# Folding the packed last block's two half-products into the layer-1 table rows with ScalarE and GpSimd instead of VectorE

A Trainium2 kernel in Tile, reviewed for correctness before it was run.

## The reference

~~~python
import numpy as np
import jax
import jax.numpy as jnp
def _softmax(x, axis=-1):
    return jax.nn.softmax(x, axis=axis)
def _gelu(x):
    return jax.nn.gelu(x, approximate=True)
def _silu(x):
    return jax.nn.silu(x)
def _sigmoid(x):
    return jax.nn.sigmoid(x)
def _layernorm(x, axis=-1, eps=1e-05):
    m = jnp.mean(x, axis=axis, keepdims=True)
    v = jnp.var(x, axis=axis, keepdims=True)
    return (x - m) / jnp.sqrt(v + eps)
def _scatter_add(tgt, idx, src, axis=0):
    return tgt.at[idx].add(src)
def _segment_sum(src, seg, n):
    return jax.ops.segment_sum(src, seg, n)
kernel_name = 'mk_gnn_resnorm_d1_gnn_r16_4ca5b6'
def setup_inputs(seed: int=0):
    np.random.seed(seed)
    _w = jnp.asarray
    def _rec_inputs():
        import jax
        import jax.numpy as jnp
        _gk = jax.random.key(seed)
        x = -0.0002221 + 1 * jax.random.normal(jax.random.fold_in(_gk, 1), (3125, 768), jnp.float32)
        _s = jax.random.randint(jax.random.fold_in(_gk, 2), (25000,), 0, 3125, jnp.int32)
        _d = jax.random.randint(jax.random.fold_in(_gk, 3), (25000,), 0, 3125, jnp.int32)
        _loop = jnp.arange(3125, dtype=jnp.int32)
        src = jnp.concatenate([_s, _d, _loop])
        dst = jnp.concatenate([_d, _s, _loop])
        _o = jnp.argsort(dst, stable=True)
        src = src[_o]
        dst = dst[_o]
        edge_type_3 = jax.random.randint(jax.random.fold_in(_gk, 12), (53125,), 0, 3, jnp.int32)
        return (x, src, dst, edge_type_3)
    x, src, dst, edge_type_3 = _rec_inputs()
    def _L0_gnn_setup():
        import jax, jax.numpy as jnp
        import numpy as np
        NEG_SLOPE = 0.2
        EPS = 1e-16
        N_NODES = 2048
        N_EDGES = 10000
        DIM = 768
        HEADS1 = 4
        OUT1 = DIM // HEADS1
        HEADS2 = 1
        OUT2 = DIM
        N_REL = 3
        def rgat_conv(x, W, q, k, b, src, dst, etype, heads, out_ch, n_nodes):
            xr = jnp.einsum('nd,rdf->rnf', x, W)
            oi = xr[etype, dst]
            oj = xr[etype, src]
            qi = oi @ q
            kj = oj @ k
            alpha = jax.nn.leaky_relu(qi + kj, NEG_SLOPE)
            m = jax.ops.segment_max(alpha, dst, num_segments=n_nodes)
            e = jnp.exp(alpha - m[dst])
            z = jax.ops.segment_sum(e, dst, num_segments=n_nodes)
            a = e / (z[dst] + EPS)
            msg = (a[:, :, None] * oj.reshape(-1, heads, out_ch)).reshape(-1, heads * out_ch)
            out = jax.ops.segment_sum(msg, dst, num_segments=n_nodes)
            return out + b
        key = jax.random.key(seed)
        ks = jax.random.split(key, 12)
        s = 0.02
        return {'x': jax.random.normal(ks[0], (N_NODES, DIM), dtype=jnp.float32), 'edge_index': jax.random.randint(ks[1], (2, N_EDGES), 0, N_NODES, dtype=jnp.int64), 'edge_type': jax.random.randint(ks[2], (N_EDGES,), 0, N_REL, dtype=jnp.int64), 'W1': jax.random.normal(ks[3], (N_REL, DIM, HEADS1 * OUT1), dtype=jnp.float32) * s, 'q1': jax.random.normal(ks[4], (HEADS1 * OUT1, HEADS1), dtype=jnp.float32) * s, 'k1': jax.random.normal(ks[5], (HEADS1 * OUT1, HEADS1), dtype=jnp.float32) * s, 'b1': jnp.zeros((HEADS1 * OUT1,), dtype=jnp.float32), 'W2': jax.random.normal(ks[6], (N_REL, DIM, HEADS2 * OUT2), dtype=jnp.float32) * s, 'q2': jax.random.normal(ks[7], (HEADS2 * OUT2, HEADS2), dtype=jnp.float32) * s, 'k2': jax.random.normal(ks[8], (HEADS2 * OUT2, HEADS2), dtype=jnp.float32) * s, 'b2': jnp.zeros((HEADS2 * OUT2,), dtype=jnp.float32)}
    _L0_gnn_all = _L0_gnn_setup()
    _L0_gnn_in = {k: v for k, v in _L0_gnn_all.items() if k in ('W1', 'q1', 'k1', 'b1', 'W2', 'q2', 'k2', 'b2')}
    del _L0_gnn_all
    return {'x': x, 'src': src, 'dst': dst, 'edge_type_3': edge_type_3, 'L0_gnn_W1': _L0_gnn_in['W1'], 'L0_gnn_q1': _L0_gnn_in['q1'], 'L0_gnn_k1': _L0_gnn_in['k1'], 'L0_gnn_b1': _L0_gnn_in['b1'], 'L0_gnn_W2': _L0_gnn_in['W2'], 'L0_gnn_q2': _L0_gnn_in['q2'], 'L0_gnn_k2': _L0_gnn_in['k2'], 'L0_gnn_b2': _L0_gnn_in['b2']}
def reference(x, src, dst, edge_type_3, L0_gnn_W1, L0_gnn_q1, L0_gnn_k1, L0_gnn_b1, L0_gnn_W2, L0_gnn_q2, L0_gnn_k2, L0_gnn_b2):
    import jax
    import jax.numpy as jnp
    def _L0_gnn_ref(x, edge_index, edge_type, W1, q1, k1, b1, W2, q2, k2, b2):
        import jax, jax.numpy as jnp
        import numpy as np
        NEG_SLOPE = 0.2
        EPS = 1e-16
        N_NODES = 2048
        N_EDGES = 10000
        DIM = 768
        HEADS1 = 4
        OUT1 = DIM // HEADS1
        HEADS2 = 1
        OUT2 = DIM
        N_REL = 3
        def rgat_conv(x, W, q, k, b, src, dst, etype, heads, out_ch, n_nodes):
            xr = jnp.einsum('nd,rdf->rnf', x, W)
            oi = xr[etype, dst]
            oj = xr[etype, src]
            qi = oi @ q
            kj = oj @ k
            alpha = jax.nn.leaky_relu(qi + kj, NEG_SLOPE)
            m = jax.ops.segment_max(alpha, dst, num_segments=n_nodes)
            e = jnp.exp(alpha - m[dst])
            z = jax.ops.segment_sum(e, dst, num_segments=n_nodes)
            a = e / (z[dst] + EPS)
            msg = (a[:, :, None] * oj.reshape(-1, heads, out_ch)).reshape(-1, heads * out_ch)
            out = jax.ops.segment_sum(msg, dst, num_segments=n_nodes)
            return out + b
        src, dst = (edge_index[0], edge_index[1])
        n = x.shape[0]
        h = rgat_conv(x, W1, q1, k1, b1, src, dst, edge_type, HEADS1, OUT1, n)
        h = jax.nn.elu(h)
        out = rgat_conv(h, W2, q2, k2, b2, src, dst, edge_type, HEADS2, OUT2, n)
        return out
    edge_index = jnp.stack([src, dst])
    x = _layernorm(x + _L0_gnn_ref(x, edge_index, edge_type_3, L0_gnn_W1, L0_gnn_q1, L0_gnn_k1, L0_gnn_b1, L0_gnn_W2, L0_gnn_q2, L0_gnn_k2, L0_gnn_b2), axis=-1)
    return x
_drawn_inputs = setup_inputs
def setup_inputs(seed=0):
    import zlib
    import numpy as np
    out = dict(_drawn_inputs(seed))
    spreads = {'L0_gnn_b1': (0.0, 0.1), 'L0_gnn_b2': (0.0, 0.1)}
    factors = {'L0_gnn_W1': 2.93, 'L0_gnn_q1': 8.0, 'L0_gnn_k1': 8.0, 'L0_gnn_q2': 8.0, 'L0_gnn_k2': 8.0}
    for name, (base, spread) in spreads.items():
        noise = np.random.default_rng([zlib.crc32(name.encode()), seed]).standard_normal(out[name].shape)
        drawn = base * np.exp(spread * noise) if base else spread * noise
        out[name] = jnp.asarray(drawn.astype(out[name].dtype))
    for name, factor in factors.items():
        out[name] = (out[name] * factor).astype(out[name].dtype)
    return out
~~~

## The kernel before

This version passed the check below.

Parts that the change does not touch are left out, as marked.

~~~python
from bisect import bisect_right
from contextlib import ExitStack
import concourse.bass as bass
import concourse.tile as tile
from concourse import mybir
from concourse._compat import with_exitstack
from concourse.masks import make_identity
F32 = mybir.dt.float32
F32R = mybir.dt.float32r
F16 = mybir.dt.float16
BF = mybir.dt.bfloat16
I32 = mybir.dt.int32
AF = mybir.ActivationFunctionType
ALU = mybir.AluOpType
AX = mybir.AxisListType
ENG = mybir.EngineType
PSUM = bass.MemoryType.PSUM
DRAM = bass.MemoryType.DRAM
P = 128
NEG_SLOPE = 0.2
EPS = 1e-16
LN_EPS = 1e-5
BIG = float(2**100)
NOWHERE = 1 << 13
REACH = 64
assert 2 * REACH == P
GRP = 8
# ... lines 28 to 50 left out
SL = 17
CAP = SL * P
SLF = 14
FRONT = 256
BACK = CAP + P + 256
WINDOW = ((0,), (0,), (0,), (0, 1), (0, 1), (1,), (1,), (1,), (1, 2), (1, 2), (2,), (2,), (2, 3), (2, 3), (3,), (3,),
          (3,))
NARROW = ((0,), (0, 1), (0, 1), (1, 2), (1, 2), (2,), (2, 3), (3,), (3, 4), (3, 4), (4, 5), (4, 5), (5, 6), (5, 6),
          (6, 7), (6, 7), (7,))
WHOLE = 2
CUT = 8
STEPS2 = {"first": (8.4, 9, 9.05, 11.3, 11.35, 17.4),
# ... lines 63 to 69 left out
          "busy": ((0.3, 40), (9.02, 12)),
          "copy": 0.1,
          "tail": 1,
          "move": 3.3,
# ... lines 74 to 97 left out
):
    nc = tc.nc
    N, D = x.shape
    R = layers[0]["W"].shape[0]
    E = src.shape[0]
    NB = (N + P - 1) // P
    NP = NB * P
    DT = D // P
    HALF = D // 2
# ... lines 107 to 109 left out
    EP = 125
    ET = E // EP
    assert EP * ET == E and D % P == 0 and H1 == 4 and l2["H"] == 1 and R == 3
    RW = D + 4
    HW = RW // 2
    EARLY = 6
    GB = NB - 4
    NX = 14
    CW = F1 + 1
    LL = FRONT + E + BACK
    NK = (NB - 1) * SL + SLF
    V, S, G, T = nc.vector, nc.scalar, nc.gpsimd, Counted(nc.tensor)
    OOB = float(1 << 20)
    dram = ctx.enter_context(tc.tile_pool(name="fdram", bufs=1, space=DRAM))
    keep = ctx.enter_context(tc.tile_pool(name="keep", bufs=1))
    first_rows = {0: 0, 1: 1, 2: 2}
    ed_d = dram.tile([4, LL], F32, name="ed_d")
    dr_d = dram.tile([1, LL], BF, name="dr_d")
    tab1 = dram.tile([NP * R, RW], F32, name="ftab1")
    tab2 = dram.tile([NP * R, RW], F32, name="ftab2")
    xb_d = dram.tile([NP + P, D], F32, name="xb_d")
    q1_d = dram.tile([NP + P, H1 * R * 3], BF, name="q1_d")
    w2_d = dram.tile([R * DT * P, 2 * D], F32, name="w2_d")
    ident = keep.tile([P, P], F32, name="fident")
    make_identity(nc, ident)
    row = keep.tile([P, P], F32, name="frow")
    G.iota(row, pattern=[[1, P]], base=0, channel_multiplier=0, allow_small_or_imprecise_dtypes=True)
    col = keep.tile([P, 1], F32, name="fcol")
    G.iota(col, pattern=[[0, 1]], base=0, channel_multiplier=1, allow_small_or_imprecise_dtypes=True)
    rel3 = keep.tile([P, R, 3], F32, name="rel3")
    for r in range(R):
        V.memset(rel3[:, r, :], float(r))
    starts = keep.tile([1, 3, 32], I32, name="starts")
    V.memset(starts, 0)
    n_all = keep.tile([P, NB + 1], F32, name="n_all")
    V.memset(n_all, 0.0)
    s_all = keep.tile([P, NB + 1], F32, name="s_all")
    V.memset(s_all, 0.0)
    cols = keep.tile([P, NB + 1], F32, name="cols")
    V.tensor_copy(cols[:, 0:1], col)
    bad = keep.tile([1, 2], F32, name="bad")
    oidx = keep.tile([P, 1], I32, name="oidx")
    flag = keep.tile([1, 1], I32, name="flag")
    ridx = keep.tile([P, NB, SL], I32, name="ridx")
    rfirst = keep.tile([P, len(first_rows), SL], I32, name="rfirst")
    dl = keep.tile([P, NB, SL], F32, name="fdl")
    rel = keep.tile([P, NB, SL], F32, name="rel")
    pall = keep.tile([P, NB, SL, H1], F32, name="pall")
    q2f = keep.tile([P, NB, R], F32, name="q2f")
    wkq2 = keep.tile([P, DT, 2 * R], F32, name="wkq2")
    WA, WB = 2 * RW, RW + H1 * R
    PIECES1 = [(0, i * HW, HW) for i in range(4)] + [(1, 0, HW), (1, HW, WB - HW)]
    PIECES2 = [(i * HW, min(HW, 2 * (D + R) - i * HW)) for i in range(4)]
    K2, Q2 = (0, 4, 1), (2, 3, 5)
    def split3(to, q, work, shape):
        c = work.tile(shape, F32, name="c3", bufs=2)
# ... lines 166 to 168 left out
        c2 = work.tile(shape, F32, name="c3", bufs=2)
        V.tensor_sub(c2, c, to[1])
        V.tensor_copy(to[2], c2)
    class Buffers:
        def __init__(self, more):
# ... lines 174 to 177 left out
            self.waiting.append(("x", 2))
            self.rows = [t[:, :D] for t in share] + more
            self.spare = list(range(6)) + [7] + list(range(len(share), len(self.rows)))
            self.at = {}
            self.go()
# ... lines 183 to 187 left out
        def go(self):
            while self.waiting and (self.spare or self.waiting[0][0] == "x"):
                kind, i = key = self.waiting.pop(0)
                if kind == "x" and i < 2:
                    x_load(i, share[6 + 2 * i])
                    continue
                if kind == "x":
# ... lines 195 to 197 left out
                    self.spare.remove(3)
                    x_load(i, share[3])
                    continue
                self.at[key] = self.spare.pop(0)
# ... lines 202 to 212 left out
    def x_split(b, to):
        xt[b] = to
        raw = xs.pop(b).rearrange("p (t n) -> p t n", t=DT)
        if packed(b):
            n = P // 2
            S.copy(to[:, 0, :, :n], raw[:, :, :n])
            V.tensor_sub(to[:, 0, :, n:], raw[:, :, :n], to[:, 0, :, :n].bitcast(F32))
            return
        S.copy(to[:, 0], raw)
        V.tensor_sub(to[:, 1], raw, to[:, 0].bitcast(F32))
    def prepare(work, pools, wide, half):
        def tile_(dt):
            return work.tile([EP, ET], dt, name="e", bufs=6)
# ... lines 226 to 228 left out
        cnt = work.tile([EP, 2], F32, name="cnt")
        pad = work.tile([4, FRONT], F32, name="pad")
        padb = work.tile([1, FRONT], BF, name="padb")
        front = work.tile([4, FRONT], F32, name="front")
# ... lines 233 to 236 left out
        ones = work.tile([EP, 1], F32, name="ones")
# ... lines 238 to 287 left out
        pc = pools[0].tile([P, 512], F32, name="pT", bufs=1)
# ... lines 289 to 301 left out
    def weights_kq(buf, work, psum, kqr, kqs, split, piece, rows_out, more):
        V.memset(kqs, 0.0)
        V.tensor_copy(kqs[:, :, 0:8], kqr.rearrange("p t s h -> p t (s h)"))
        def warm(n):
            bank = psum.tile([P, 512], F32, name="bank", bufs=2)
# ... lines 307 to 309 left out
        def turn(m):
            r, t = divmod(2 * m, DT)
            made = parts[m] = []
            if r == 0:
                for i in range(2):
                    pt = psum.tile([P, 2, 512], F32, name="pt", bufs=2)
# ... lines 316 to 320 left out
            for i in range(2):
                if r == 0:
                    to = work.tile([P, DT // 2, 2 * P], F32, name="t", bufs=4)
                    (V.tensor_copy if i else S.copy)(
                        to.rearrange("p f (c n) -> p c f n", c=2),
                        made[i][:, :, :DT // 2 * P].rearrange("p c (f n) -> p c f n", f=DT // 2))
# ... lines 327 to 329 left out
            for c in (range(2) if m != 2 else (1, 0)):
                i = 2 * m + c
                hi, lo = (w[:, :, :F1] for w in heads(t + c, r))
                own = buf["W", i].rearrange("p (h f) -> p h f", h=H1)
                S.copy(hi, own)
                (V if i % 3 == 2 else G).tensor_sub(lo, own, hi.bitcast(F32))
                if i == 5:
# ... lines 337 to 339 left out
        def product(m):
            r, t = divmod(2 * m, DT)
            pk = psum.tile([P, 512], F32, name="bank", bufs=2)
# ... lines 343 to 346 left out
            sm = work.tile([P, P], F32, name="sm", bufs=2)
            S.copy(sm, pk[:, :P])
            prod[m] = r, t, sm
        def place(r, t, sm):
            pb = psum.tile([P, 2, 512], F32, name="pt", bufs=2)
            T.transpose(pb[:, 0, :P], sm, ident)
            parts = pb[:, 0, :P].rearrange("p (g k) -> p g k", g=4)[:, :, :8]
            g = work.tile([P, 2, 8], F32, name="g16", bufs=2)
# ... lines 355 to 407 left out
    def paced(i, stage, b, j, ahead, waits=True):
        if j == 0:
            reached[stage, b] = T.cycles
        if waits and (stage, b - 1) in reached and b > 1:
            a, e = reached[stage, b - 1], reached[stage, b]
            name = T.before((e if ahead < 0 else a) + (j + ahead) * (e - a) / SL)
            tc.add_manual_dep(i.ins, name, whole_dep, reason="the gathers keep the pace of the products")
# ... lines 415 to 431 left out
    def c_load(work, b):
        r0 = start(b, regs)
        n = slots(b)
        nx = work.tile([P, 1], F32, name="nx", bufs=1)
        nc.sync.dma_start(nx, at(ed_d, 1, n * P, [[0, P], [1, 1]], r0))
        dw = work.tile([SL, P], F32, name="dw", bufs=1)
# ... lines 438 to 490 left out
    def d_row(o, q, b, p, po):
        n = P // 2
        S.copy(o[:, :HW], po[:, :HW])
        if packed(b):
            V.tensor_add(o[:n, :HW], o[:n, :HW], po[n:, :HW])
        to = tab1[b * P * R:(b + 1) * P * R, :].rearrange("(p r) f -> p r f", r=R)
        nc.sync.dma_start(to[:, p // 2, p % 2 * HW:(p % 2 + 1) * HW], o[:, :HW])
        if p == len(PIECES1) - 1:
            q1s = q.tile([P, H1 * R, 3], BF, name="q1s", bufs=2)
            q1 = po[:, HW:HW + H1 * R]
            if packed(b):
                q1 = q.tile([P, H1 * R], F32, name="q1p", bufs=1)
                V.tensor_copy(q1, po[:, HW:HW + H1 * R])
                V.tensor_add(q1[:n], q1[:n], po[n:, HW:HW + H1 * R])
            split3([q1s[:, :, i] for i in range(3)], q1, q, [P, H1 * R])
            nc.sync.dma_start(q1_d[b * P:(b + 1) * P, :], q1s.rearrange("p k s -> p (k s)"))
    def stretches(rows, at_, a, e):
# ... lines 508 to 516 left out
    def phase1(pre, work, psum, left, due, more):
        st = a_st
        b2r = share[5][:, :D]
        nc.sync.dma_start(b2r, l2["b"][None, :].to_broadcast([P, D]))
        banks[:] = [psum.tile([P, 512], F32, name=f"po{i}", bufs=1) for i in range(2)]
        outs = [share[i][:, c * HW:(c + 1) * HW] for i in range(3) for c in range(2)]
        def a_index(b):
            s = st[b]
            t = s["pi"] = work.tile([P, 64], F32, name="pi", bufs=2)
# ... lines 526 to 529 left out
        def a_index2(b):
# ... lines 531 to 534 left out
            inv = work.tile([P, SL], F32, name="inv", bufs=2)
# ... lines 536 to 540 left out
        counts = work.tile([32, 32], F32, name="counts", bufs=1)
        V.memset(counts, 0.0)
        def c_next(b):
# ... lines 544 to 546 left out
            lim = work.tile([P, 1], F32, name="lim", bufs=2)
            V.tensor_scalar(lim, n, float(P), float(N), op0=ALU.add, op1=ALU.min)
            V.tensor_scalar(m, nx, 1.0 / BIG, lim, op0=ALU.mult, op1=ALU.min)
            own = work.tile([P, 1], F32, name="own", bufs=2)
            V.tensor_scalar(own, m, BIG, None, op0=ALU.mult)
            V.tensor_scalar(dw[:k], dw[:k], own[:k], 0.0, op0=ALU.is_lt, op1=ALU.add, accum_out=counts[:k, 0:1])
            line = work.tile([32, 32], F32, name="line", bufs=1)
            V.transpose(line, counts)
            cnt = work.tile([1, 1], F32, name="cnt", bufs=2)
# ... lines 556 to 560 left out
            low = work.tile([P, 1], I32, name="low", bufs=2)
            V.tensor_scalar(low, n_all[:, m], col, None, op0=ALU.add)
            V.tensor_single_scalar(low, low, P - 1, op=ALU.bitwise_and)
            V.tensor_copy(cols[:, m], low)
        def a_last():
            V.tensor_scalar(oidx, n_all[:, NB - 1:NB], col, None, op0=ALU.add)
            V.tensor_scalar(starts[0:1, 2, :NB], n_all[0:1, :NB], float(N - P), None, op0=ALU.min)
            more = work.tile([1, 2], F32, name="more", bufs=1)
# ... lines 569 to 571 left out
        def s_load1(b):
            if b == GB:
                s_load(b, [shared[:, 7:9, :].rearrange("p n f -> p (n f)").bitcast(BF)[:, :CAP]])
            elif b == NB - 1:
                s_load(b, [work.tile([P, D], F32, name="xr", bufs=1).bitcast(BF), work.tile([P, D], BF, name="w2j", bufs=1)])
            else:
                s_load(b, [work.tile([P, CAP], BF, name="sT", bufs=2)])
        def q_load1(b):
            q_load(b, work.tile([P, H1 * R * 3], BF, name="q1", bufs=4))
# ... lines 581 to 587 left out
        def a_oh(b):
            s = st[b]
            s["oh"] = work.tile([P, SL, R * 3], F32, name="oh", bufs=2)
# ... lines 591 to 593 left out
        def a_q2(b):
            s = st[b]
            pq = psum.tile([P, 2, 512], F32, name="pq", bufs=2)
# ... lines 597 to 602 left out
        def a_q3(b):
# ... lines 604 to 607 left out
            tq = work.tile([P, SL, H1, R * 3], F32, name="tq", bufs=1)
# ... lines 609 to 615 left out
        def d_load(b):
            n = {GB + 1: 8, GB + 2: 6}.get(b, 7 if b % 2 else None)
            x_load(b, work.tile([P, D], F32, name="xr", bufs=1) if n is None else share[n])
        def d_split(b):
            x_split(b, work.tile([P, 2, DT, P], F32R, **spare[b]) if b in spare else pre.tile(
                [P, 2, DT, P], F32R, name="xT", bufs=2))
        def p_load(b):
            a = share[4][:, :D]
            n = min(P, N - b * P)
            if n < P:
                V.memset(a, 0.0)
            nc.sync.dma_start(a[:n], x[b * P:b * P + n, :])
        def p_plus(b):
            a = share[4][:, :D]
            V.tensor_add(a, a, b2r)
            nc.sync.dma_start(xb_d[b * P:(b + 1) * P, :], a)
        w2 = {}
        kq2 = work.tile([P, 2, D], F32, name="kq2", bufs=1)
        def w_load(i):
# ... lines 635 to 637 left out
            r, t = divmod(i, DT)
            w2[i] = share[3][:, :D]
            for p, at, n in feature_rows(t):
                G.dma_start(w2[i][p:p + n], l2["W"][r, at:at + n, :])
        def w_split(i):
            w = w2.pop(i)
            r, t = divmod(i, DT)
            if r < WHOLE:
                hl = work.tile([P, 2, D], F32R, name="w2hl", bufs=1)
                S.copy(hl[:, 0, :], w)
                V.tensor_sub(hl[:, 1, :], w, hl[:, 0, :].bitcast(F32))
            for s in range(2):
                j = work.tile([P, D], BF, name="w2j", bufs=1)
# ... lines 651 to 654 left out
        def pad_rows():
            o = share[3]
            V.memset(o, 0.0)
            nc.sync.dma_start(q1_d[NP:, :], o[:, :H1 * R * 3 // 2].bitcast(BF))
# ... lines 659 to 662 left out
        TAIL = 6 * (GB - 1)
# ... lines 664 to 690 left out
        for i in range(R * DT):
            when(6 * (2 + i), w_load, i)
            when(6 * (2 + i) + 2, w_split, i)
        for p, (r, f, n) in enumerate(((0, 0, HW), (0, HW, D - HW), (1, 0, HW), (1, HW, D - HW))):
            when(TAIL + 4 * p + 5, second_weights, r, f, n)
        for c in range(2):
# ... lines 697 to 711 left out
    def phase2(work, psum):
        bias1 = work.tile([P, F1], F32, name="fbias1", bufs=1)
# ... lines 714 to 718 left out
        banks[:] = [psum.tile([P, 512], F32, name=f"po{i}", bufs=1) for i in range(2)]
        rows = [work.tile([P, RW], F32, name=f"r2_{i}", bufs=1) for i in range(WHOLE)]
        tails = [work.tile([P, 4], F32, name=f"t2_{i}", bufs=1) for i in range(2)]
# ... lines 722 to 724 left out
        als = [work.tile([P, SL + 2, H1], F32, name=f"al{i}", bufs=1) for i in range(2)]
        near = [work.tile([P, SL, H1], F32, name=f"near{i}", bufs=1) for i in range(2)]
# ... lines 727 to 744 left out
        def f_load(b, u):
            a, e = part(b, u)
            f = st["f", b, u] = exbuf.tile([H1 * (SL - CUT), W3 + 1], F32, name="f", bufs=2)
            nc.sync.dma_start(f[:H1 * (e - a)], at(ed_d, 3, a * P - REACH - 1, [[P, e - a], [0, H1], [1, W3 + 1]],
                                                   start(b, regs)))
        def alpha(b, u):
            if u == 0:
                st["a", b] = work.tile([P, SL, H1], F32, name="a", bufs=2)
# ... lines 753 to 764 left out
        def turn(b, u):
            a, e = part(b, u)
            n = H1 * (e - a)
            pa = st["pa", b, u] = psum.tile([P, 512], F32, name=f"pa{u}", bufs=1)
            T.transpose(pa[:n, P:2 * P], als[b % 2][:, 1 + a:1 + e].rearrange("p j h -> p (j h)"), ident)
            T.transpose(sides(pa[:n]), near[b % 2][:, a:e].rearrange("p j h -> p (j h)"), ident)
        def scan(b, u):
# ... lines 772 to 774 left out
            F = work.tile([H1 * (SL - CUT), W3], F32, name="F", bufs=1)[:n]
            V.tensor_tensor_scan(F, f[:, 0:W3], pa[:n, P - REACH:2 * P + REACH], -3e38, op0=ALU.add, op1=ALU.max)
            B = work.tile([H1 * (SL - CUT), P + REACH], F32, name="B", bufs=1)[:n]
            V.tensor_tensor_scan(B[:, ::-1], f[:, REACH + 1:W3 + 1][:, ::-1], F[:, REACH:][:, ::-1], -3e38,
                                 op0=ALU.add, op1=ALU.max)
            e = st["e", b, u] = work.tile([H1 * (SL - CUT), P], F32, name="e", bufs=2)[:n]
# ... lines 781 to 786 left out
        def marks(b):
            o = st["marks", b] = work.tile([P, 24, 32], F32, name="marks", bufs=1)
# ... lines 789 to 800 left out
        def weigh(b, u):
            a, e_ = part(b, u)
            n = H1 * (e_ - a)
            sel = st["sel", b, u] = work.tile([P, 13, H1, 32], F32, name="sel", bufs=2)
# ... lines 805 to 815 left out
        def sums(b, u, part=None):
# ... lines 817 to 823 left out
            for j, t in sorted(mine)[{None: slice(None), 0: slice(n), 1: slice(n, None)}[part]]:
                c = t // 2
                own = [x for x in every if x[1] // 2 == c]
                if (j, t) == own[0]:
                    acc[c] = psum.tile([P, 512], F32, name=f"acc{c}", bufs=1)
# ... lines 829 to 834 left out
        first_row = work.tile([P, NB], F32, name="first_row", bufs=1)
        moved = work.tile([P, NB], F32, name="moved", bufs=1)
# ... lines 837 to 850 left out
        def e_y(b):
            s = blk[b]
            acc = [a[:, :HW].rearrange("p (w f) -> p w f", w=2) for a in s["acc"]]
            rz = work.tile([P, 2, 2], F32, name="rz", bufs=2)
            for c in range(2):
                V.tensor_scalar(rz[:, c], acc[c][:, :, F1], EPS, None, op0=ALU.add)
            V.reciprocal(rz, rz)
            y = s["y"] = work.tile([P, 4, F1], F32, name="y", bufs=1)
            s["rest"] = work.tile([P, 2 * P], F32, name="rest", bufs=1)
# ... lines 860 to 862 left out
        def e_x(b):
            s = blk[b]
            ey = psum.tile([P, 2, 512], F32, name="pt", bufs=1)
# ... lines 866 to 884 left out
        def high_parts(s, c):
            hT = s["hT"].rearrange("p s t (w i) -> p s t w i", i=32)
            pt = s["pt"][:, c].rearrange("p (w h i) -> p h w i", h=H1, i=32)
            if c == 0:
                S.copy(hT[:, 0, :H1], pt)
                return
            for to, rest in rests(s, 0):
                S.copy(to, rest)
        def low_parts(s, c):
            hT = s["hT"].rearrange("p s t (w i) -> p s t w i", i=32)
# ... lines 895 to 912 left out
        def e_t(b):
            s = blk[b]
            s["pt"] = psum.tile([P, 2, 512], F32, name="pt", bufs=1)
            s["hT"] = work.tile([P, 2, DT, P], F32R, name="hT", bufs=2)
# ... lines 917 to 941 left out
        def d_row(b, p):
            s = blk[b]
            po = s["po", p]
            r, c = divmod(p, 2)
            n = HW if c == 0 else D + 1 - HW
            S.copy(rows[r][:, c * HW:c * HW + n], po[:, :n])
            if b == NB - 1:
                f = slice(c * HW, (c + 1) * HW)
                nc.sync.dma_start(s["rows"][:, r, f], rows[r][:, f])
            elif c == 1:
                nc.sync.dma_start(s["rows"][:, r, :], rows[r])
        def d_tail(b, p):
            s = blk[b]
            po = s.pop(("po", p))
            n = D + 1 - HW
            if p == 1:
                t = tails[b % 2]
# ... lines 959 to 974 left out
        for b in range(NB):
# ... lines 976 to 992 left out
            for i, (a, e, m) in enumerate(STEPS2["d"]):
                for j in range(m):
                    when(at_0 + a + (e - a) * j / m, d_part, b)
                    n += 1
                    for p in range(4):
                        if n == 18 * (p + 1):
                            when(at_0 + a + (e - a) * j / m + STEPS2["copy"], d_row, b, p)
                            when(at_0 + a + (e - a) * j / m + STEPS2["tail"], d_tail, b, p)
            assert n == 72
# ... lines 1002 to 1009 left out
    def phase3(work, psum):
# ... lines 1011 to 1014 left out
        spare_rows = work.tile([P, 4, RW], F32, name="spare_rows", bufs=1)
        ring += [(spare_rows, i) for i in range(4)]
        als = [work.tile([P, SL + 3], F32, name=f"al2_{i}", bufs=1) for i in range(2)]
        next_to = [work.tile([P, SL], F32, name=f"next{i}", bufs=1) for i in range(2)]
# ... lines 1019 to 1024 left out
        one = work.tile([P, P], F32, name="one", bufs=1)
# ... lines 1026 to 1045 left out
        near = work.tile([P, NB, SL], F32, name="near", bufs=1)
        V.tensor_single_scalar(near, dl, 255.0, op=ALU.min)
        whole = work.tile([P, 2, NB, SL], F32, name="whole", bufs=1)
# ... lines 1049 to 1053 left out
        code = work.tile([P, NB, n_places], F32, name="code", bufs=1)
# ... lines 1055 to 1058 left out
        asked = work.tile([P, NB, SL], F32, name="asked", bufs=1)
# ... lines 1060 to 1064 left out
        node = work.tile([P, R, span], F32, name="node", bufs=1)
        for r in range(R):
            V.tensor_single_scalar(node[:, r], row[:, :span], 256.0 * r, op=ALU.add)
        bank = psum.tile([P, 512], F32, name="bc", bufs=1)
        dense = [psum.tile([P, 512], F32, name=f"D{c}", bufs=1) for c in range(2)]
# ... lines 1070 to 1073 left out
        half = work.tile([P, 2], F32, name="half", bufs=1)
        hi = work.tile([P, 1], I32, name="hi", bufs=1)
# ... lines 1076 to 1079 left out
        both = [work.tile([P, P], F32, name=f"both{u}", bufs=1) for u in range(2)]
# ... lines 1081 to 1090 left out
        def f_load(b):
            s = blk[b]
            s["f"] = exbuf.tile([H1 * (SL - CUT), W3 + 1], F32, name="f", bufs=2)[:SL]
            nc.sync.dma_start(s["f"], at(ed_d, 3, -REACH - 1, [[P, SL], [1, W3 + 1]], start(b, regs)))
        def a_q(b):
            s = blk[b]
            s["qd"] = work.tile([P, R, P], F32, name="qd", bufs=1)
# ... lines 1098 to 1103 left out
        def a_q3(b, a, e):
            s = blk[b]
            if a == 0:
                s["qe"] = work.tile([P, SL], F32, name="qe", bufs=2)
            q = s["pq"][:, :R * P].rearrange("p (r n) -> p r n", r=R)
            for j in range(a, e):
                n = span if (b == 0 and j == SLF - 1) else 32
                n0 = 16 * wide[j]
                junk = work.tile([P, R, span], F32, name="junk", bufs=2)[:, :, :n]
                V.scalar_tensor_tensor(junk, node[:, :, :n], asked[:, b, j:j + 1], q[:, :, n0:n0 + n],
                                       op0=ALU.is_equal, op1=ALU.mult, accum_out=s["qe"][:, j:j + 1])
        def a_alpha(b):
            s = blk[b]
            a = work.tile([P, SL], F32, name="a", bufs=2)
# ... lines 1118 to 1125 left out
        def a_turn(b):
            pa = blk[b]["pa"] = psum.tile([P, 512], F32, name="pa", bufs=1)
            T.transpose(pa[:SL, P:2 * P], als[b % 2][:, 1:SL + 1], ident)
            T.transpose(sides(pa[:SL]), next_to[b % 2], ident)
        def a_scan(b):
            s = blk[b]
            pa, f = s["pa"], s["f"]
            F = work.tile([SL, W3], F32, name="F", bufs=1)
            V.tensor_tensor_scan(F, f[:, 0:W3], pa[:SL, P - REACH:2 * P + REACH], -3e38, op0=ALU.add, op1=ALU.max)
            B = work.tile([SL, P + REACH], F32, name="B", bufs=1)
            V.tensor_tensor_scan(B[:, ::-1], f[:, REACH + 1:W3 + 1][:, ::-1], F[:, REACH:][:, ::-1], -3e38,
                                 op0=ALU.add, op1=ALU.max)
            s["e"] = work.tile([SL, P], F32, name="e", bufs=2)
# ... lines 1139 to 1145 left out
        def marks(b):
            n = len(places(b))
            o = blk[b]["marks"] = work.tile([P, 32, 32], F32, name="marks", bufs=2)
# ... lines 1149 to 1162 left out
        def sums(b, i):
            s = blk[b]
            if i == 0:
                s["acc"] = [psum.tile([P, 2, 512], F32, name=f"acc{u}", bufs=1) for u in range(2)]
# ... lines 1167 to 1177 left out
        def r_own(b, c):
            s = blk[b]
            if c == 0:
                s["A"] = work.tile([P, 2, HALF], F32, name="A", bufs=1)
# ... lines 1182 to 1186 left out
        def r_zc(b):
            s = blk[b]
            s["z"] = work.tile([P, 2], F32, name="z", bufs=2)
# ... lines 1190 to 1195 left out
        def r_z2(b):
            s = blk[b]
            z = s["zz"] = work.tile([P, 2], F32, name="zz", bufs=2)
# ... lines 1199 to 1208 left out
        def w2_high(t):
            S.copy(w2h[t], w2[:, t, :])
        def w2_low(t):
            V.tensor_sub(w2l[t], w2[:, t, :], w2h[t].bitcast(F32))
# ... lines 1213 to 1220 left out
        def r_high(b, c):
            s = blk[b]
            if c == 0:
                s["AT"] = ATs[0] if split(b) else work.tile([P, D], F32, name="AT", bufs=1)
            f = slice(c * HALF, (c + 1) * HALF)
            S.copy(halves(s["AT"][:, f]), halves(dense[c][:, :HALF])[:, :, ::-1, :])
        def r_low(b, c):
            f = slice(c * HALF, (c + 1) * HALF)
# ... lines 1229 to 1249 left out
        def windows():
            lim = work.tile([P, 2, SL], F32, name="lim", bufs=1)
# ... lines 1252 to 1255 left out
            own = work.tile([P, NB], F32, name="own3", bufs=1)
            V.tensor_sub(own, n_all[:, 1:NB + 1], n_all[:, :NB])
            v = [work.tile([P, NB, SL], BF, name=f"v{i}", bufs=1) for i in range(2)]
# ... lines 1259 to 1263 left out
            out_ = work.tile([P, 1], F32, name="outside", bufs=1)
# ... lines 1265 to 1270 left out
        def e_y(b):
            s = blk[b]
            y = s["y"]
            stats = s["stats"] = work.tile([P, 3, V.BN_STATS_DIM], F32, name="stats", bufs=2)
# ... lines 1275 to 1278 left out
        def e_n(b):
            s = blk[b]
            stats = s.pop("stats")
            s["mv"] = work.tile([P, V.BN_AGGR_DIM], F32, name="mv", bufs=2)
            V.bn_aggr(s["mv"], stats)
            s["sd"] = work.tile([P, 1], F32, name="sd", bufs=2)
# ... lines 1285 to 1288 left out
        spare = work.tile([1, 1], F32, name="spare", bufs=1)
# ... lines 1290 to 1292 left out
        def e_low(b):
# ... lines 1294 to 1296 left out
            s["low"] = work.tile([P, 1], F32, name="low", bufs=2)
            V.scalar_tensor_tensor(s["low"], s["mv"][:, 0:1], -1.0, sd, op0=ALU.mult, op1=ALU.mult)
        def e_out(b):
            s = blk[b]
            y = s["y"]
            if b < NB - 1:
                S.activation(y, y, AF.Identity, bias=s["low"], scale=s["sd"])
            else:
                S.activation(y[:, :HALF], y[:, :HALF], AF.Identity, bias=s["low"], scale=s["sd"])
                V.tensor_scalar(y[:, HALF:], y[:, HALF:], s["sd"], s["low"], op0=ALU.mult, op1=ALU.add)
            if b == NB - 1:
                i = G.indirect_dma_start(out=out, out_offset=_index(oidx), in_=y, in_offset=None, bounds_check=N - 1,
# ... lines 1309 to 1314 left out
            if b > 0:
                tc.add_manual_dep(i.ins, stored[-1].name, whole_dep, reason="the next group's rows go over this one's")
# ... lines 1317 to 1357 left out
    with tc.manual_schedule():
        with tc.tile_pool(name="share", bufs=1) as pool:
            shared = pool.tile([P, 9, RW], F32, name="share")
            share = [shared[:, i, :] for i in range(9)]
            xbs = [t[:, :D] for t in share[:2]]
            weights = [None, None]
            banks = []
            with tc.tile_pool(name="wbuf", bufs=1) as wbuf:
                weights[0] = [wbuf.tile([P, DT, WA], F32R, name=f"wa{s}") for s in "HL"]
                with tc.tile_pool(name="wrest", bufs=1) as wrest, tc.tile_pool(name="pre", bufs=1) as pre:
                    weights[1] = [wrest.tile([P, DT, WB], F32R, name=f"wb{s}") for s in "HL"]
# ... lines 1369 to 1373 left out
                    for i in range(2):
                        edge_rows.append(pre.tile([64, P], F32, name=f"T{i}"))
                        V.memset(edge_rows[-1], 0.0)
                    pools = []
                    bits = prepare(pre, pools, share[8], share[6].bitcast(BF))
                    def more(n):
                        for _ in range(n):
                            next(bits, None)
                    with tc.tile_pool(name="work0", bufs=1) as work, tc.tile_pool(
                        name="psum0", bufs=1, space=PSUM
                    ) as psum:
                        ahead = work.tile([P, 5, D], F32, name="ahead", bufs=1)
                        buf = Buffers([ahead[:, i, :] for i in range(5)])
                        kqr = work.tile([P, DT, 2, H1], F32, name="kqr", bufs=1)
                        for s, name in ((0, "k"), (1, "q")):
                            nc.scalar.dma_start(kqr[:, :, s, :], l1[name].rearrange("(t p) h -> p t h", p=P))
                        kqs = work.tile([P, DT, 32], F32, name="kqs")
                        banks[:] = [psum.tile([P, 512], F32, name=f"po{i}") for i in range(2)]
                        outs = [share[i][:, c * HW:(c + 1) * HW] for i in (6, 8) for c in range(2)]
                        shown = []
                        def rows_out(n):
# ... lines 1395 to 1397 left out
                        def split(b):
                            x_split(b, pre.tile([P, 2, DT, P], F32R, name="xT", bufs=2))
                        weights_kq(buf, work, psum, kqr, kqs, split, lambda: next(left), rows_out, more)
                        rows_out(0)
                    with tc.tile_pool(name="work1", bufs=1) as work, tc.tile_pool(
# ... lines 1403 to 1406 left out
                with tc.tile_pool(name="exbuf", bufs=1) as exbuf:
                    extra = exbuf.tile([P, NX, RW], F32, name="extra")
                    with tc.tile_pool(name="work2", bufs=1) as work, tc.tile_pool(
# ... lines 1410 to 1412 left out
                    with tc.tile_pool(name="work3", bufs=1) as work, tc.tile_pool(
# ... lines 1414 to 1427 left out
):
    nc = tc.nc
    N, D = x.shape
    R = layers[0]["W"].shape[0]
    E = src.shape[0]
    NB = (N + P - 1) // P
    NP = NB * P
    DT = D // P
    HALF = D // 2
    EP = 125
    ET = E // EP
    assert EP * ET == E and D % P == 0
    NS = (E + NB * P) // P + 1
    NSP = (NS + GRP - 1) // GRP * GRP
    GG, GJ = 17, 25
    assert GG * GJ == ET
    dram = ctx.enter_context(tc.tile_pool(name="dram", bufs=1, space=DRAM))
    const = ctx.enter_context(tc.tile_pool(name="const", bufs=1))
    wpool = ctx.enter_context(tc.tile_pool(name="wpool", bufs=1))
    ident = const.tile([P, P], F32, name="ident")
    make_identity(nc, ident)
    ident16 = const.tile([P, P], BF, name="ident16")
    nc.vector.tensor_copy(ident16, ident)
    row = const.tile([P, P], F32, name="row")
    nc.gpsimd.iota(row, pattern=[[1, P]], base=0, channel_multiplier=0,
                   allow_small_or_imprecise_dtypes=True)
    col = const.tile([P, 1], F32, name="col")
    nc.gpsimd.iota(col, pattern=[[0, 1]], base=0, channel_multiplier=1,
                   allow_small_or_imprecise_dtypes=True)
    rec = const.tile([P, NS, 4], I32, name="rec")
    dl = const.tile([P, NS], F32, name="dl")
    first = const.tile([P, NS], F32, name="first")
    dest = const.tile([P, NS], I32, name="dest")
    rec_d = dram.tile([P * NS, 4], I32, name="rec_d")
    drow_d = dram.tile([NSP, P], BF, name="drow_d")
    def load_weights(ly):
        H = ly["H"]
        w = wpool.tile([P, DT, R, 2, HALF + 4], F32, name="w")
        kq = wpool.tile([P, DT, 2, H], F32, name="kq")
# ... lines 1467 to 1475 left out
    def attention_weights(ly, w, kq, work, psum):
        H = ly["H"]
        for r in range(R):
            for t in range(DT):
                wT = work.tile([P, DT, P], F32, name="wT")
                for g in range(2):
                    pt = psum.tile([P, 512], F32, name="pt")
                    for j in range(3):
                        nc.tensor.transpose(pt[:, j * P:(j + 1) * P], w[:, t, r, g, j * P:(j + 1) * P], ident)
                    nc.scalar.copy(wT[:, 3 * g:3 * g + 3, :].rearrange("p a b -> p (a b)"), pt[:, :3 * P])
                pk = psum.tile([P, 512], F32, name="po", bufs=4)
                for f in range(DT):
                    nc.tensor.matmul(pk[:, :2 * H], wT[:, f, :], kq[:, f].rearrange("p s h -> p (s h)"),
                                     start=(f == 0), stop=(f == DT - 1))
                nc.scalar.copy(w[:, t, r, :, HALF:HALF + H], pk[:, :2 * H].rearrange("p (s h) -> p s h", s=2))
    def table_rows(ly, work):
        H = ly["H"]
        F = D // H
        rows = [work.tile([P, D + 2 * H], F32, name=f"row{i}", bufs=1) for i in range(3)]
# ... lines 1495 to 1497 left out
    def dense(ly, block, w, rows, tab, qtab, work, psum, before=None):
        H = ly["H"]
        F = D // H
        CW = HALF + H
        RW = D + 2 * H
        HC = max(H // 2, 1)
        n_rows = 0
        ahead = []
        for b in range(NB):
# ... lines 1507 to 1510 left out
            xT = work.tile([P, DT, P], F32, name="xT", bufs=2)
            for g in range(2):
                pt = psum.tile([P, 512], F32, name="pt")
# ... lines 1514 to 1516 left out
            qt = work.tile([P, R, 4], F32, name="qt", bufs=2)
            for r in range(R):
                o = rows[n_rows % 3]
                n_rows += 1
                for c in range(2):
                    po = psum.tile([P, 512], F32, name="po", bufs=4)
# ... lines 1523 to 1539 left out
    def count_edges(prep):
        srci = prep.tile([EP, ET], I32, name="srci")
        dsti = prep.tile([EP, ET], I32, name="dsti")
        eti = prep.tile([EP, ET], I32, name="eti")
        for t, a in ((dsti, dst), (srci, src), (eti, etype)):
            nc.scalar.dma_start(t, a.rearrange("(p t) -> p t", p=EP))
        pad = prep.tile([P, NS, 4], I32, name="pad")
# ... lines 1547 to 1550 left out
        blk = prep.tile([EP, ET], I32, name="blk")
        nc.vector.tensor_single_scalar(blk, dsti, 7, op=ALU.logical_shift_right)
        erec = prep.tile([EP, ET, 4], I32, name="erec")
# ... lines 1554 to 1557 left out
        oh = prep.tile([EP, NB, ET], BF, name="oh")
        nc.vector.tensor_tensor(oh, blk[:, None, :].to_broadcast([EP, NB, ET]),
                                row[:EP, :NB, None].to_broadcast([EP, NB, ET]), op=ALU.is_equal)
        s = prep.tile([EP, NB, ET], F32, name="s")
# ... lines 1562 to 1568 left out
        cnt = prep.tile([EP, NB], F16, name="cnt")
        nc.vector.tensor_copy(cnt, s[:, :, ET - 1])
        below = prep.tile([EP, EP], F16, name="below")
        nc.vector.tensor_scalar(below, row[:EP, :EP], col[:EP], None, op0=ALU.is_gt)
        ones = prep.tile([EP, P], F16, name="ones")
        nc.vector.memset(ones, 1.0)
        return dict(erec=erec, oh=oh, s=s, cnt=cnt, below=below, ones=ones)
    def place_edges(prep, psum, erec, oh, s, cnt, below, ones):
        pc = psum.tile([P, 2, 64], F32, name="pc", bufs=1)
        nc.tensor.matmul(pc[:, 0, :NB], ones, cnt, start=True, stop=True)
        nc.tensor.matmul(pc[:EP, 1, :NB], below, cnt, start=True, stop=True)
        ni = prep.tile([P, NB], I32, name="ni")
        nc.vector.tensor_scalar(ni, pc[:, 0, :NB], float(P - 1), None, op0=ALU.add)
        nc.vector.tensor_single_scalar(ni, ni, 7, op=ALU.logical_shift_right)
        nf = prep.tile([P, NB], F32, name="nf")
        nc.vector.tensor_scalar(nf, ni, 1.0, None, op0=ALU.max)
        start = prep.tile([P, NB + 1], F32, name="start")
# ... lines 1586 to 1588 left out
        base = prep.tile([EP, NB], F32, name="base")
# ... lines 1590 to 1593 left out
        place = prep.tile([EP, ET], F32, name="place")
        nc.vector.tensor_reduce(place, s.rearrange("p b t -> p t b"), AX.X, ALU.add)
        pi = prep.tile([EP, ET], I32, name="pi")
        nc.vector.tensor_copy(pi, place)
        lo = prep.tile([EP, ET], I32, name="lo")
        hi = prep.tile([EP, ET], I32, name="hi")
        nc.vector.tensor_single_scalar(lo, pi, P - 1, op=ALU.bitwise_and)
        nc.vector.tensor_single_scalar(hi, pi, 7, op=ALU.logical_shift_right)
        to = prep.tile([EP, ET], I32, name="to")
# ... lines 1603 to 1610 left out
        ks = prep.tile([P, NS], F32, name="ks")
        nc.gpsimd.iota(ks, pattern=[[1, NS]], base=0, channel_multiplier=0,
                       allow_small_or_imprecise_dtypes=True)
        ks1 = prep.tile([P, NS], F32, name="ks1")
        nc.vector.tensor_scalar(ks1, ks, 1.0, None, op0=ALU.add)
        sb = prep.tile([P, NS], F32, name="sb")
        last = prep.tile([P, NS], F32, name="last")
# ... lines 1618 to 1630 left out
    def read_slots(prep, psum, scattered):
        i = nc.gpsimd.dma_start(rec, rec_d.rearrange("(p k) c -> p k c", k=NS))
        whole = mybir.DependencyInfo(mybir.DependencyClass.Sync, mybir.DependencyReason.DATA)
        for j in scattered:
            tc.add_manual_dep(i.ins, j.name, whole, reason="every record is in place")
        nc.vector.tensor_copy(dl, rec[:, :, 2])
        for k0 in range(0, NSP, P):
            n = min(P, NSP - k0)
            m = min(n, NS - k0)
            pd = psum.tile([P, P], F32, name="pd", bufs=1)
            nc.tensor.transpose(pd[:m, :], dl[:, k0:k0 + m], ident)
            dr = prep.tile([P, P], BF, name="dr", bufs=2)
# ... lines 1643 to 1646 left out
    def edges(ly, tab, qtab, agg, work, psum):
        H = ly["H"]
        F = D // H
        RW = D + 2 * H
        AW = D + H if H > 1 else RW
        m_old = work.tile([P, H], F32, name="m", bufs=6)
        nc.vector.memset(m_old, 0.0)
        acc = work.tile([P, AW], F32, name="acc", bufs=5)
# ... lines 1655 to 1657 left out
        def load(k):
            if k % GRP == 0:
                st["drow"] = work.tile([P, GRP, P], BF, name="drow", bufs=3)
                nc.sync.dma_start(st["drow"], drow_d[k:k + GRP, :][None, :, :].to_broadcast([P, GRP, P]))
            g = work.tile([P, RW], F32, name="g", bufs=11)
            nc.gpsimd.indirect_dma_start(out=g, out_offset=None, in_=tab, in_offset=_index(rec[:, k, 0:1]))
            q = work.tile([P, 4], F32, name="q", bufs=5)
            nc.gpsimd.indirect_dma_start(out=q, out_offset=None, in_=qtab, in_offset=_index(rec[:, k, 1:2]))
            st[k] = {"g": g, "q": q, "drow": st["drow"][:, k % GRP, :]}
        def scores(k):
            s = st[k]
            al = work.tile([P, H], F32, name="al", bufs=7)
            nc.vector.tensor_add(al, s["g"][:, RW - H:RW], s["q"][:, :H])
            nc.vector.scalar_tensor_tensor(al, al, NEG_SLOPE, al, op0=ALU.mult, op1=ALU.max)
            sT = work.tile([P, P], F32, name="sT", bufs=6)
            nc.vector.tensor_scalar(sT, s["drow"], col, None, op0=ALU.is_equal)
            pen = work.tile([P, P], BF, name="pen", bufs=4)
            nc.vector.tensor_scalar(pen, s["drow"], col, -BIG, op0=ALU.not_equal, op1=ALU.mult)
            sel = work.tile([P, P], F32, name="sel", bufs=7)
            nc.vector.tensor_scalar(sel, row, dl[:, k:k + 1], None, op0=ALU.is_equal)
            s.update(al=al, sT=sT, pen=pen, sel=sel)
        def by_node(k):
            s = st[k]
            pa = psum.tile([P, H, P], F32, name="pa", bufs=2)
# ... lines 1682 to 1687 left out
        def maxima(k):
            s = st[k]
            tm = work.tile([P, H], F32, name="tm", bufs=2)
            nc.vector.tensor_reduce(tm, s["pa"], AX.X, ALU.max)
            m = work.tile([P, H], F32, name="m", bufs=6)
            f = first[:, k:k + 1]
            nc.vector.scalar_tensor_tensor(m, state["m"], f, tm, op0=ALU.add, op1=ALU.max)
            fall = work.tile([P, H], F32, name="fall", bufs=3)
            nc.vector.scalar_tensor_tensor(fall, state["m"], f, m, op0=ALU.add, op1=ALU.subtract)
            sc = work.tile([P, H], F32, name="sc", bufs=6)
# ... lines 1698 to 1700 left out
        def by_edge(k):
            s = st[k]
            pm = psum.tile([P, H], F32, name="pm", bufs=2)
            nc.tensor.matmul(pm, s["sT"], s["m"], start=True, stop=True)
            s.update(pm=pm)
        def weights(k):
            s = st[k]
            ex = work.tile([P, H], F32, name="ex", bufs=3)
            nc.vector.tensor_sub(ex, s["al"], s["pm"])
            p = work.tile([P, H], F32, name="p", bufs=3)
            nc.scalar.activation(p, ex, AF.Exp)
            sw = work.tile([P, H, P], F32, name="sw", bufs=3)
# ... lines 1713 to 1715 left out
        def sums(k):
            s = st[k]
            po = psum.tile([P, 2, 512], F32, name="po", bufs=2)
# ... lines 1719 to 1731 left out
        def gather_up(k):
            s = st[k]
            acc = work.tile([P, AW], F32, name="acc", bufs=5)
# ... lines 1735 to 1760 left out
    def per_node(ly, n, a, plus, work):
        H = ly["H"]
        F = D // H
        rz = work.tile([P, H], F32, name="rz", bufs=3)
# ... lines 1765 to 1767 left out
        y = work.tile([P, D], F32, name="y", bufs=3)
# ... lines 1769 to 1773 left out
    def spread_bias(ly, work):
        b = work.tile([P, D], F32, name="bias", bufs=1)
# ... lines 1776 to 1778 left out
    def tables(n, ly):
        RW = D + 2 * ly["H"]
        AW = D + ly["H"] if ly["H"] > 1 else RW
        return (dram.tile([R * NP, RW], F32, name=f"tab{n}"), dram.tile([R * NP, 4], F32, name=f"qtab{n}"),
                dram.tile([NP, AW], F32, name=f"agg{n}"))
# ... lines 1784 to 1786 left out
    with tc.tile_pool(name="prep", bufs=1) as prep, tc.tile_pool(name="dwork", bufs=2) as work, tc.tile_pool(
        name="dpsum", bufs=2, space=PSUM
    ) as psum:
        tail = prep.tile([P, D], F32, name="tail")
        nc.vector.memset(tail, 0.0)
        def x_block(b):
            n = min(P, N - b * P)
            t = work.tile([P, D], F32, name="xb", bufs=4) if n == P else tail
# ... lines 1795 to 1804 left out
    with tc.tile_pool(name="ework", bufs=2) as work, tc.tile_pool(name="epsum", bufs=2, space=PSUM) as psum:
        w2, kq2 = load_weights(l2)
        edges(l1, tab1, qtab1, agg1, work, psum)
    with tc.tile_pool(name="dwork2", bufs=2) as work, tc.tile_pool(name="dpsum2", bufs=2, space=PSUM) as psum:
        bias1 = spread_bias(l1, work)
        def h_block(b):
            n = min(P, N - b * P)
            a = work.tile([P, agg1.shape[1]], F32, name="a", bufs=3)
            nc.sync.dma_start(a[:n], agg1[b * P:b * P + n, :])
            y = per_node(l1, n, a, bias1, work)
            low = work.tile([P, D], F32, name="low", bufs=2)
# ... lines 1816 to 1818 left out
            h = work.tile([P, D], F32, name="h", bufs=4)
# ... lines 1820 to 1825 left out
    with tc.tile_pool(name="ework2", bufs=2) as work, tc.tile_pool(name="epsum2", bufs=2, space=PSUM) as psum:
        edges(l2, tab2, qtab2, agg2, work, psum)
    with tc.tile_pool(name="fwork", bufs=3) as work:
        bias2 = spread_bias(l2, work)
        for b in range(NB):
            n = min(P, N - b * P)
            a = work.tile([P, agg2.shape[1]], F32, name="a")
            nc.sync.dma_start(a[:n], agg2[b * P:b * P + n, :])
            xb = work.tile([P, D], F32, name="xr")
# ... lines 1835 to 1837 left out
            stats = work.tile([P, 2, nc.vector.BN_STATS_DIM], F32, name="stats")
            for c in range(2):
                nc.vector.bn_stats(stats[:n, c, :], y[:n, c * HALF:(c + 1) * HALF])
            mv = work.tile([P, nc.vector.BN_AGGR_DIM], F32, name="mv")
            nc.vector.bn_aggr(mv[:n], stats[:n])
            sd = work.tile([P, 1], F32, name="sd")
# ... lines 1844 to 1846 left out
            low = work.tile([P, 1], F32, name="low")
            nc.vector.scalar_tensor_tensor(low[:n], mv[:n, 0:1], -1.0, sd[:n], op0=ALU.mult, op1=ALU.mult)
            o = work.tile([P, D], F32, name="o")
            nc.scalar.activation(o[:n], y[:n], AF.Identity, bias=low[:n], scale=sd[:n])
            nc.scalar.dma_start(out[b * P:b * P + n, :], o[:n])
_INS = ["x", "src", "dst", "edge_type_3"] + [f"L0_gnn_{n}{i}" for i in (1, 2) for n in ("W", "q", "k", "b")]
def kernel(**inputs):
# ... lines 1854 to 1865 left out
    for name in _INS + list(laid):
        a = _np.ascontiguousarray(laid[name] if name in laid else inputs[name])
        arrays[f"in_{name}_dram"] = a
        args[name] = nc.dram_tensor(f"in_{name}_dram", a.shape, _mybir.dt.from_np(a.dtype), kind="ExternalInput").ap()
    o = nc.dram_tensor("out_0_dram", tuple(inputs["x"].shape), F32, kind="ExternalOutput").ap()
# ... lines 1871 to 1886 left out
~~~

## The change

For a packed block, the rows (at most 64 real ones) occupy PSUM partitions 0–63 with their high parts and partitions 64–127 with their low parts, so `d_row` must add the two halves. This version takes that work off VectorE. ScalarE evacuates the lower half of the bank into a row of the shared buffer, `share[4]`, and GpSimd adds it to the output row. One copy, wide enough to cover both the row columns and the attention columns, also supplies the later addition into `q1`.

~~~diff
--- before.py
+++ after.py
@@ -491,18 +491,20 @@
     def d_row(o, q, b, p, po):
         n = P // 2
         S.copy(o[:, :HW], po[:, :HW])
         if packed(b):
-            V.tensor_add(o[:n, :HW], o[:n, :HW], po[n:, :HW])
+            low = share[4][:n, :HW + H1 * R]
+            S.copy(low, po[n:, :HW + H1 * R])
+            G.tensor_add(o[:n, :HW], o[:n, :HW], low[:, :HW])
         to = tab1[b * P * R:(b + 1) * P * R, :].rearrange("(p r) f -> p r f", r=R)
         nc.sync.dma_start(to[:, p // 2, p % 2 * HW:(p % 2 + 1) * HW], o[:, :HW])
         if p == len(PIECES1) - 1:
             q1s = q.tile([P, H1 * R, 3], BF, name="q1s", bufs=2)
             q1 = po[:, HW:HW + H1 * R]
             if packed(b):
                 q1 = q.tile([P, H1 * R], F32, name="q1p", bufs=1)
-                V.tensor_copy(q1, po[:, HW:HW + H1 * R])
-                V.tensor_add(q1[:n], q1[:n], po[n:, HW:HW + H1 * R])
+                S.copy(q1, po[:, HW:HW + H1 * R])
+                G.tensor_add(q1[:n], q1[:n], low[:, HW:])
             split3([q1s[:, :, i] for i in range(3)], q1, q, [P, H1 * R])
             nc.sync.dma_start(q1_d[b * P:(b + 1) * P, :], q1s.rearrange("p k s -> p (k s)"))
     def stretches(rows, at_, a, e):
         i = a
~~~

## The check

The check is the build for the chip, then a run in the instruction-level simulator with its race detector on. The run must end, and the outputs must be finite and agree with the reference within bounds. The ways it can end:

A. it passes
B. a data race: two accesses to the same memory (SBUF, PSUM or DRAM) that nothing orders, a PSUM bank conflict among them
C. a semaphore race: a wait that different increments can meet, or an increment or clear that is not ordered with a wait and can change what the wait sees
D. deadlock or hang: instructions wait on each other for ever, whether the build finds the cycle, the simulator stops, or the run times out
E. NaN or inf turns up in an output or on the way
F. wrong values: finite, but they differ from the reference by more than the check allows
G. a read of memory that was never written or still holds another tile's data, or an access out of bounds
H. the build refuses the kernel: no space, an operand or instruction that the hardware rules do not allow, or a check of the builder such as low-precision accumulation
I. the chip stops the program with an error

## The review, before the run

**Sizes.** D = 768, so RW = 772 and HW = 386. H1·R = 12 and WB = 784. PIECES1 has six pieces: the first five are HW = 386 columns wide, and the last is WB − HW = 398. N = 3125 gives NB = 25. The last block has 53 rows, which fit in n = 64, so it is the natural packed block.

**Width of the new PSUM read (least trusted).** `S.copy(low, po[n:, :HW + H1 * R])` runs for every piece p of a packed block, always over 398 columns. The old code read `po[n:, :HW]` for every piece, and touched `HW:HW + H1 * R` only under `p == len(PIECES1) - 1`. For pieces 0–4 the product fills 386 columns, so columns 386–397 on partitions 64–127 are read without this piece having written them.

Older pieces could have left something there. `banks` holds two tiles, po0 and po1, and a block has six pieces. If the banks alternate, as two tiles suggest, and each block's pieces follow one another, pieces 0, 2 and 4 use po0 and pieces 1, 3 and 5 use po1. In that order an even count per block keeps that parity from block to block.

Bank po1 therefore received 398 columns from piece 5 of earlier blocks. Bank po0 has then received only 386 when the packed block begins, so its columns 386–397 have no earlier writer in the phase-1 tile. Those bytes were either never written, and so are NaN, or they belong to a tile of the closed `psum0` pool.

A start matmul does not help. The Trainium skill's PSUM page says that `first_mm` clears only the written bits over the bank, and leaves unwritten bytes as they were. The simulator should object at piece 0 of the packed block. The arithmetic of `d_row` itself would survive, because `d_row` consumes `low[:, HW:]` only at piece 5, after a fresh copy. The bank selection line is left out, so the alternation is inferred.

**Reuse of `share[4]`.** `p_load` fills `share[4][:, :D]`, and `p_plus` adds `b2r` and stores to `xb_d`. Dependencies on `shared` are tracked, so there is no unordered access. However, a `d_row` of the packed block traced between a `p_load` and its `p_plus` would overwrite x on partitions 0–63, columns 0–397. The `when` lines for these steps are not shown. This is the second risk: wrong values, or NaN reaching `xb_d` through the columns above.

**Ordering across engines.**
- `o` is written by ScalarE, updated by GpSimd and then read by `nc.sync.dma_start`; all accesses are to tracked tiles, so this is safe.
- `low` at piece p+1 must wait for GpSimd's read at piece p; this is a tracked WAR.
- The bank is released after ScalarE's reads. GpSimd reads only `o`, `low` and `q1`, all in SBUF, so the rule against GpSimd in PSUM holds.
- The PE can wait on ScalarE for the bank. Nothing shown makes those ScalarE copies wait on later PE work, so no cycle appears.

**Shapes and operands.**
- `share[4]` has 772 columns, so 398 fit; `po` has 512, so the access stays inside the tile.
- `low` is assigned in the same call before `low[:, HW:]` is used, under the same `packed(b)` test.
- `low[:, HW:]` is [64, 12] and matches `q1[:n]`.
- The copy moves partitions 64–127 to 0–63, a shift the old VectorE add also made. Both GpSimd inputs start at partition 0.
- `q1` is filled on all 128 partitions before `split3` reads it.

**Numerics.** The fp32 copies keep the values, and the two additions have the same operands as before. The intended sums are unchanged.

**Slots and space.** No new tile or tag is added, so SBUF and PSUM budgets are unchanged.

Chances: A 17%, B 2%, C 1%, D 2%, E 16%, F 9%, G 51%, H 1%, I 1%.

Forecast: G.

## The result

The version read memory that it had not written, or went out of bounds.

~~~text
RuntimeError: Attempt to read data for psum tensor po0_700 (id: 30) accessed memory that's partially uninitialized
~~~

## Why

**The fault.** `d_row` handles one piece of one block per call. Under `packed(b)` the new code reads the lower half of the bank at one fixed width, whatever the piece:

`low = share[4][:n, :HW + H1 * R]`
`S.copy(low, po[n:, :HW + H1 * R])`

D is 768, so RW = D + 4 = 772, HW = RW // 2 = 386, H1 * R = 12 and WB = RW + 12 = 784. `PIECES1` holds four pieces of HW columns, then `(1, 0, HW)`, then `(1, HW, WB - HW)`. Pieces 0 to 4 are 386 columns wide, and only piece 5 is 398. On the first five pieces the copy therefore asks for columns 386 to 397 of partitions 64 to 127, which that piece's product does not fill.

**How the message comes about.** Phase 1 and the setup stage each place two tiles in `banks`, `po0` and `po1`. If pieces alternate between them and each block's pieces follow one another, six pieces per block keep the same parity from block to block. `po0` has then received only pieces 0, 2 and 4, each 386 columns wide, when the packed block begins. `po1` receives piece 5, so its columns 386 to 397 hold data once an earlier block has gone through it.

On that reading no piece has written those twelve columns of `po0` by then, and the other 386 are written. This matches the words "psum tensor po0_700" and "partially uninitialized".

**Why it is this line.** Every other PSUM read in the changed function was there before, in a version that passed:
- `S.copy(o[:, :HW], po[:, :HW])` is untouched.
- The old `V.tensor_add` already read `po[n:, :HW]`.
- `S.copy(q1, po[:, HW:HW + H1 * R])` replaces a `V.tensor_copy` of the same columns, under the same test for the last piece.

The old code read `po[n:, HW:HW + H1 * R]` only under `if p == len(PIECES1) - 1:`. The new bytes are exactly `po[n:, HW:HW + H1 * R]` on pieces 0 to 4.

**Repair.** No repair is shown. The smallest one gives the copy the width of its piece (not run):

`m = HW + (H1 * R if p == len(PIECES1) - 1 else 0)`
`low = share[4][:n, :m]`
`S.copy(low, po[n:, :m])`

This cures the cause rather than silencing the check: each call reads only columns that its own product wrote. `low[:, :HW]` stays valid for every piece, and `low[:, HW:]` still has 12 columns at piece 5, the only place that uses it. A memset of the bank would probably also satisfy the checker (not run), but only by filling bytes that nobody needs.

The two `G.tensor_add` lines and the move of the `q1` copy from VectorE to ScalarE have nothing to do with the fault. They read SBUF, or PSUM columns that were read before.

**Not settled.** The line that chooses the bank and the body of `packed` are left out, so the alternation, the block and the piece at which the run stopped are inferred. The message does not tell which pool's `po0` it names. The run stopped here, so it does not show whether borrowing `share[4]` clashes with `p_load` and `p_plus`, or whether the outputs would have been right.

## On a chip

By the code shown, `d_row` itself would take no harm from this over-read on a chip: the twelve stale columns land in `low[:, HW:]`, which `d_row` reads only at piece 5, after a fresh copy of valid data. The Trainium skill's PSUM page says that within one runtime process PSUM data persist from kernel to kernel, and that the first kernel of a fresh process reads zeros, so the copy would take in stale values or zeros without an error. The overwrite of `share[4]`, which `p_plus` also reads, these twelve columns included, is a question that nothing shown settles.

## The review in hindsight

The review named the line, the columns and the bank. The deciding step was to set the fixed width of 398 against the widths in `PIECES1`, and to note that the old code touched `HW:HW + H1 * R` only for the last piece. Following six pieces over two banks, on the inferred alternation, then pointed to `po0` as the bank that had got no wide piece by then, and the tool named `po0`.

Besides the alternation, the review left two details open. It expected the objection "at piece 0 of the packed block", and the message gives no piece. It also left open whether the bytes were never written or belonged to a closed tile; the message says uninitialized.

One statement stays untested: "Dependencies on `shared` are tracked, so there is no unordered access" rests on `shared = pool.tile([P, 9, RW], F32, name="share")` being a pool tile, a line the review did not quote. The run ended before it could settle the reuse of `share[4]`.

## What to carry to other kernels

When several narrow reads are merged into one wide copy, compare its width with what the producer writes on every trip, not only on the trip that needs the full width. With rotating banks, count which bank each narrow and wide piece lands in, because a bank that gets only narrow pieces keeps columns that none of those pieces wrote. A read of unwritten bytes fails a checker that follows the written state of PSUM even if its result is never used, so make the width depend on the piece.
